# A change to a kernel

A Trainium2 kernel in raw Bass. Each change is traced through the code before it is run; then its result is given, and at the end why.

## The inputs

From the reference program:

~~~python
kernel_name = 'mk_adj_resnorm_d4_adj_r2_6dda3e'
~~~

The reference program's inputs, by name, type and shape:

~~~text
x: float32 [8, 1024, 128]
adj: int32 [8, 1024, 1024]
L0_gnn_W_a: float32 [128, 128]
L0_gnn_bias: float32 [1, 128]
L1_gnn_W: float32 [128, 128]
L1_gnn_b: float32 [128]
L1_gnn_a: float32 [64, 1]
L2_gnn_W: float32 [128, 128]
L2_gnn_a: float32 [256, 1]
L3_gnn_W: float32 [128, 128]
L3_gnn_a: float32 [256, 1]
~~~

## The kernel

This version passes the check below. Parts that the changes do not touch are left out, as marked.

~~~python
import concourse.bass as bass
from concourse import mybir
from concourse.alu_op_type import AluOpType as ALU
from contextlib import ExitStack
F32 = mybir.dt.float32
BF16 = mybir.dt.bfloat16
I32 = mybir.dt.int32
ACT = mybir.ActivationFunctionType
AX = mybir.AxisListType
MAXIMUM = bass.bass_isa.ReduceOp.max
class Signal:
    def __init__(self, semaphore, per_round):
        self.sem, self.per_round = semaphore, per_round
    def at(self, rnd, k):
        return self.sem, rnd * self.per_round + k + 1
def graph_attention_stack(nc, x_in, adj_in, w0_in, bias0_in, w1_in, b1_in, a1_in, w2_in, a2_in, w3_in, a3_in, out):
    B, N, F = x_in.shape
    P = 128
    NT = N // P
    HALF = 512
    SLOTS = 2
    ROUNDS = B // SLOTS
    NL0 = SLOTS * NT
    SLOPE0, SLOPE = 0.1, 0.2
    EPS = 1e-5
    MASKED = -float(2 ** 53)
    HEADS = {1: 4, 2: 1, 3: 1}
    DH = {l: F // HEADS[l] for l in HEADS}
    W = {0: w0_in, 1: w1_in, 2: w2_in, 3: w3_in}
    UNITS = [(1, s, h) for s in range(SLOTS) for h in range(HEADS[1])] + [(l, s, 0) for l in (2, 3) for s in range(SLOTS)]
    NU = len(UNITS)
    PREPS = [(l, s) for l in (1, 2, 3) for s in range(SLOTS)]
    NU1 = SLOTS * HEADS[1]
    RING = 10
    CRING = 8
    MRING = 3
    SRING = 8
    GRING = 2
    C1 = DH[1] + 1
    PARTS = 3
    BLOCKS_PER_BANK = 3
    x_v = x_in.rearrange("b (t p) f -> b p t f", p=P)
    out_v = out.rearrange("b (t p) f -> b p t f", p=P)
    adj_v = adj_in.rearrange("b (t p) m -> b t p m", p=P)
    ctx = ExitStack()
    with ctx:
# ... lines 47 to 64 left out
        adjT = [sb(f"adjT{s}", [P, NT, N], BF16) for s in range(SLOTS)]
        x = [sb(f"x{s}", [P, NT, F]) for s in range(SLOTS)]
        xT = [sb(f"xT{s}", [P, N]) for s in range(SLOTS)]
        h = [sb(f"h{s}", [P, NT, F]) for s in range(SLOTS)]
        v1 = [sb(f"v1_{s}", [P, NT, PARTS, HEADS[1], 2 * C1], BF16) for s in range(SLOTS)]
# ... lines 70 to 72 left out
        not_adjT = sb("not_adjT", [P, NT, N], BF16)
# ... lines 74 to 82 left out
        compared = ring[:, 0:CRING // 2, :].bitcast(BF16).rearrange("p a (b n) -> p (a b) n", b=2)
        signs = ring[:, 4:4 + SRING // 2, :].bitcast(BF16).rearrange("p a (b n) -> p (a b) n", b=2)
# ... lines 85 to 87 left out
        top = sb("top", [P, NL0])
# ... lines 89 to 108 left out
        mean_exp = [sb(f"mean_exp{s}", [P, F]) for s in range(SLOTS)]
        ps = ctx.enter_context(nc.psum_tensor("ps", [P, 8, HALF], F32))
        def banks(a, n):
            return ps[:, a:a + n, :].rearrange("p b c -> p (b c)")
        scores_ps = [banks(0, 2), banks(2, 2)]
        probT_ps = banks(4, 2)
# ... lines 115 to 120 left out
        PER_BANK = {1: 4, 2: 3, 3: 3}
# ... lines 122 to 124 left out
        def unit_block(u, it):
            l = UNITS[u][0]
            b, i = divmod(it, PER_BANK[l])
            return ps[:, UNIT_BANKS[u][b], i * COLS[l]:(i + 1) * COLS[l]]
# ... lines 129 to 144 left out
        def signal(name, per_round):
            primed.append(Signal(sem(name), per_round))
            return primed[-1]
# ... lines 148 to 151 left out
        out_done = [signal(f"out_done{s}", 16) for s in range(SLOTS)]
        mask_made = signal("mask_made", NL0)
        maskT_done = signal("maskT_done", NL0)
        adjT_made = signal("adjT_made", NL0)
        xT_done = signal("xT_done", SLOTS + len(PREPS))
        xT_made = signal("xT_made", SLOTS + len(PREPS))
        xw_done = signal("xw_done", SLOTS)
        xw_made = signal("xw_made", SLOTS)
        scores_done = signal("scores_done", NL0)
        pos_made = signal("pos_made", NL0)
        top_made = signal("top_made", NL0)
# ... lines 163 to 168 left out
        h_made = signal("h_made", 2 * SLOTS)
        mean_made = signal("mean_made", len(PREPS))
        t_made = signal("t_made", len(PREPS))
# ... lines 172 to 180 left out
        signs_made = signal("signs_made", NU1 * NT)
        compared_made = signal("compared_made", NU1 * NT)
        compared_used = signal("compared_used", NU1 * NT)
# ... lines 184 to 189 left out
        v1_made = signal("v1_made", 2 * SLOTS)
        g_nat_made = signal("g_nat_made", SLOTS)
        weights_made = signal("weights_made", (NU - NU1) * NT)
        weights_used = signal("weights_used", (NU - NU1) * NT)
        inv_made = signal("inv_made", NU - NU1)
        mean_exp_made = signal("mean_exp_made", NU - NU1)
        mean_elu_made = signal("mean_elu_made", NU - NU1)
        unit_read = signal("unit_read", NU)
        z1_made = signal("z1_made", SLOTS)
        filled = signal("filled", 3 * SLOTS)
        x_raised = signal("x_raised", 3 * SLOTS)
# ... lines 201 to 245 stand in the diff
                sp.sem_inc(s.sem, 1)
            for l in W:
                sp.dma_start(w[l][:, 0:F], W[l]).then_inc(weights_in, 16)
            sp.dma_start(bias0[:, :], bias0_in.broadcast_to([P, F])).then_inc(weights_in, 16)
            sp.dma_start(b1[:, :], b1_in.rearrange("(a f) -> a f", a=1).broadcast_to([P, F])).then_inc(weights_in, 16)
            sp.dma_start(b1_col[:, :], b1_in.rearrange("(f a) -> f a", a=1)).then_inc(weights_in, 16)
            sp.wait_ge(zeroed, 1)
            D1 = DH[1]
            for k in range(HEADS[1]):
                rows = slice(k * D1, (k + 1) * D1)
                sp.dma_start(a_row[1][rows, k * D1:k * D1 + 1], a1_in[0:D1, :]).then_inc(weights_in, 16)
                sp.dma_start(a_col[1][rows, k:k + 1], a1_in[D1:2 * D1, :]).then_inc(weights_in, 16)
            sp.dma_start(a_col[2][:, :], a2_in[0:F, :]).then_inc(weights_in, 16)
            sp.dma_start(a_row[2][:, :], a2_in[F:2 * F, :]).then_inc(weights_in, 16)
            sp.dma_start(a_row[3][:, :], a3_in[0:F, :]).then_inc(weights_in, 16)
            sp.dma_start(a_col[3][:, :], a3_in[F:2 * F, :]).then_inc(weights_in, 16)
            with sp.Fori(0, ROUNDS) as rnd:
                for n in range(NL0):
                    sp.wait_ge(*mask_made.at(rnd, max(0, n - 1)))
                    sp.dma_start(raw[:, n % 2, :], adj_v[rnd * SLOTS + n // NT, n % NT, :, :]).then_inc(adj_in_done[n % 2].sem, 16)
                    if n == 1:
# ... lines 267 to 275 stand in the diff
        @block.tensor
        def _(pe):
            T = nc.tensor
            pe.wait_ge(weights_in, 16 * WEIGHT_DMAS)
            pe.wait_ge(iota_done, 3)
            for l in HEADS:
                last = T.transpose(ps[:, 0, (l - 1) * P:l * P], w[l][:, 0:F], ident[:, :])
# ... lines 283 to 290 left out
            T.matmul(ps[:, 2, 8:9], a_row[1][:, :], b1_col[:, :], start=True, stop=True).then_inc(setup_pe, 1)
            pe.wait_ge(setup_dve, 3)
            def transpose_x(s, dst, k):
                for jt in range(NT):
                    last = T.transpose(dst[:, jt * P:(jt + 1) * P], x[s][:, jt, :], ident[:, :])
                last.then_inc(xT_done.sem, 1)
            with pe.Fori(0, ROUNDS) as rnd:
                def scores(n):
                    s, it = divmod(n, NT)
# ... lines 300 to 305 stand in the diff
                    for c in range(N // HALF):
                        cols = slice(c * HALF, (c + 1) * HALF)
                        T.matmul(dst[:, cols], h[s][:, it, :], xT[s][:, cols], start=True, stop=False)
                        last = T.matmul(dst[:, cols], identb[:, :], mask[:, n % MRING, cols], start=False, stop=True)
                    last.then_inc(scores_done.sem, 1)
# ... lines 311 to 318 stand in the diff
                def transpose_probs(n):
                    pe.wait_ge(*prob_made.at(rnd, n + 1))
# ... lines 321 to 327 stand in the diff
                def weigh_x(n):
                    pe.wait_ge(*probT_made.at(rnd, n + 1))
                    if n >= 1:
                        pe.wait_ge(*z0_made.at(rnd, n))
                    for jt in range(NT):
                        last = T.matmul(av_ps, probT[n % 2][:, jt * P:(jt + 1) * P], x[n // NT][:, jt, :], start=(jt == 0), stop=(jt == NT - 1))
                    last.then_inc(av_done.sem, 1)
                def prep_transpose(l, s):
                    i = PREPS.index((l, s))
                    pe.wait_ge(*x_made.at(rnd, 2 * (l - 1) + s + 1))
                    if i == 0:
                        pe.wait_ge(*top_made.at(rnd, NL0 - 1))
                    elif i == 1:
                        pe.wait_ge(*z0_made.at(rnd, NL0))
                        pe.wait_ge(*adjT_made.at(rnd, NL0))
# ... lines 343 to 347 left out
                def prep_features(l, s):
# ... lines 349 to 362 left out
                def prep_rows(l, s):
                    i = PREPS.index((l, s))
                    pe.wait_ge(*xT_made.at(rnd, SLOTS + i + 1))
                    if PREP_BANKS[l, s][0] == 6:
                        pe.wait_ge(*t_made.at(rnd, i + 1))
                        pe.wait_ge(*(h_made if l == 1 else v_made).at(rnd, 2 if l == 1 else 1))
                        if l == 2:
                            pe.wait_ge(*h_made.at(rnd, 3))
# ... lines 371 to 373 left out
                def link(s, half):
                    pe.wait_ge(*v1_made.at(rnd, 2 * s + 2))
                    pe.wait_ge(*adjT_made.at(rnd, (s + 1) * NT))
                    if s == 0:
                        pe.wait_ge(*probT_made.at(rnd, NL0))
                    for first, n, bank in (LINK_GROUPS[2:] if half else LINK_GROUPS[:2]):
                        if half:
                            pe.wait_ge(*links_made.at(rnd, 2 * s + 1))
                        for i in range(n):
                            for jt in range(NT):
                                for part in range(PARTS):
                                    last = T.matmul(ps[:, bank, i * HEADS[1] * C1:(i + 1) * HEADS[1] * C1],
# ... lines 386 to 409 stand in the diff
                        pe.wait_ge(*v_made.at(rnd, u - NU1 + 1))
                        if l == 2:
                            pe.wait_ge(*h_made.at(rnd, SLOTS + s + 1))
                        pe.wait_ge(*mean_made.at(rnd, PREPS.index((l, s)) + 1))
                        if u == NU1:
                            pe.wait_ge(*unit_read.at(rnd, NU1 - 1))
                            pe.wait_ge(*links_made.at(rnd, 2 * SLOTS))
                    q = (u - NU1) * NT + jt
                    pe.wait_ge(*weights_made.at(rnd, q + 1))
                    for it in range(NT):
                        first = jt == 0 and it % PER_BANK[l] == 0
# ... lines 421 to 458 stand in the diff
            for l in HEADS:
                V.memset(a_col[l][:, :], 0.0)
                V.memset(a_row[l][:, :], 0.0)
            V.memset(ones[:, :], 1.0)
# ... lines 463 to 476 left out
            with dve.Fori(0, ROUNDS) as rnd:
                steps = [0]
                def chained(instruction):
                    steps[0] += 1
                    instruction.then_inc(dve_step.sem, 1)
                    dve.wait_ge(*dve_step.at(rnd, steps[0]))
# ... lines 483 to 488 left out
                def row_top(n):
                    dve.wait_ge(*pos_made.at(rnd, n + 1))
                    dve.sem_inc(dve_passed, 1)
                    chained(V.tensor_tensor_reduce(out=pos[n % 2], in0=scores_ps[n % 2], in1=pos[n % 2], scale=1.0, scalar=-3.0e38,
                                                   op0=ALU.add, op1=ALU.max, accum_out=top[:, n:n + 1]))
                    V.tensor_scalar(empty[n // NT][:, n % NT:n % NT + 1], top[:, n:n + 1], MASKED / 2, None, ALU.is_lt)
                    V.tensor_scalar(neg_top[:, n:n + 1], top[:, n:n + 1], -1.0, None, ALU.mult).then_inc(top_made.sem, 1)
                def normalise0(n):
                    dve.wait_ge(*prob_made.at(rnd, n + 1))
                    chained(V.reciprocal(inv_total[:, n:n + 1], total[:, n:n + 1]))
# ... lines 499 to 505 stand in the diff
                    else:
                        dve.wait_ge(*x_raised.at(rnd, SLOTS * (l - 1) + s + 1))
                    if l > 1:
# ... lines 509 to 517 stand in the diff
                            chained(V.tensor_tensor(x[s][:, :, :], tmp[s][:, :, :], x[s][:, :, :], ALU.add))
                        else:
                            chained(V.scalar_tensor_tensor(out=x[s][:, :, :], in0=tmp[s][:, :, :], scalar=1.0, in1=x[s][:, :, :], op0=ALU.min, op1=ALU.add))
                    for it in range(NT):
                        last = V.bn_stats(stats[s][:, it, :], x[s][:, it, :])
                    chained(last)
                    dve.sem_inc(dve_passed, 1)
                    for it in range(NT):
                        last = V.bn_aggr(mean_var[s][:, it, :], stats[s][:, it, :])
                    last.then_inc(var_made.sem, 1)
                def norm(l, s):
# ... lines 529 to 533 left out
                    last.then_inc(x_made.sem, 1)
                def terms(l, s):
# ... lines 536 to 549 left out
                def mean(l, s):
# ... lines 551 to 557 left out
                def mean_elu(l, s):
# ... lines 559 to 563 left out
                def offsets(l, s):
# ... lines 565 to 571 left out
                def values(l, s):
# ... lines 573 to 587 left out
                def read1(u):
# ... lines 589 to 598 left out
                    last.then_inc(unit_read.sem, 1)
                    dve.wait_ge(*unit_read.at(rnd, u + 1))
# ... lines 601 to 606 left out
                def read(u):
                    l, s, k = UNITS[u]
                    if l == 1:
                        return read1(u)
                    dve.wait_ge(*weights_used.at(rnd, (u - NU1 + 1) * NT))
                    sums = den[u % 2]
                    for first, n, src in bank_groups(u):
                        last = V.scalar_tensor_tensor(out=sums[:, first:first + n], in0=empty[s][:, first:first + n], scalar=float(N),
# ... lines 615 to 620 stand in the diff
                            dve.wait_ge(*high_made.at(rnd, i + 1))
                            V.tensor_tensor(v_rest[i][:, :, :, :], v_rest[i][:, :, :, :], v1[s][:, :, 0, :, i * C1:(i + 1) * C1],
                                            ALU.subtract).then_inc(rest_made.sem, 1)
                def lowest(l, s):
                    if s == 0:
                        for i in range(2):
                            dve.wait_ge(*middle_made.at(rnd, i + 1))
                            V.tensor_tensor(v1[s][:, :, 2, :, i * C1:(i + 1) * C1], v_rest[i][:, :, :, :], v1[s][:, :, 1, :, i * C1:(i + 1) * C1],
                                            ALU.subtract).then_inc(v1_made.sem, 1)
                def weights(u, jt):
                    l, s, k = UNITS[u]
                    if jt == 0:
                        dve.wait_ge(*g_spread.at(rnd, u - NU1 + 1))
                        dve.wait_ge(*ed_made.at(rnd, PREPS.index((l, s)) + 1))
                    q = (u - NU1) * NT + jt
                    if q >= RING:
                        dve.wait_ge(*weights_used.at(rnd, q - RING + 1))
                    elif q >= RING - CRING // 2:
                        dve.wait_ge(*compared_used.at(rnd, NU1 * NT))
                    elif q < SRING // 2:
# ... lines 641 to 647 stand in the diff
                    if n + 1 < NL0:
                        make_mask(n + 1)
                    if n < NL0:
                        row_top(n)
                    if n >= 3:
                        normalise0(n - 3)
# ... lines 654 to 679 stand in the diff
            S = nc.scalar
            with act.Fori(0, ROUNDS) as rnd:
                def copy_xT(i, s, src):
                    act.wait_ge(*xT_done.at(rnd, i + 1))
                    if i < SLOTS:
                        act.wait_ge(*weights_used.at(rnd, 0))
                        S.activation(xT[s][:, :], src, ACT.Copy).then_inc(xT_made.sem, 1)
                    else:
                        S.activation(xT[s][:, :], src, ACT.Copy, accum_out=x_sum[s][:, 0:1]).then_inc(xT_made.sem, 1)
                        act.wait_ge(*xT_made.at(rnd, i + 1))
                        S.activation(x_sum_wide[s][:, :], ones[:, :], ACT.Copy, scale=x_sum[s][:, 0:1]).then_inc(x_sum_made.sem, 1)
                def copy_adjT(n):
                    act.wait_ge(*maskT_done.at(rnd, n + 1))
                    s, it = divmod(n, NT)
                    S.activation(adjT[s][:, :, it * P:(it + 1) * P], maskT_ps.rearrange("p (t i) -> p t i", t=NT), ACT.Copy,
                                 bias=1.0, scale=-1.0 / MASKED).then_inc(adjT_made.sem, 1)
# ... lines 696 to 700 left out
                def exponential(n):
                    act.wait_ge(*top_made.at(rnd, n + 1))
                    if n >= 2:
                        act.wait_ge(*probT_done.at(rnd, n - 1))
                    S.activation(prob[n % 2], pos[n % 2], ACT.Exp, bias=neg_top[:, n:n + 1], accum_out=total[:, n:n + 1]).then_inc(prob_made.sem, 1)
                def copy_probT(n):
# ... lines 707 to 709 left out
                    S.activation(probT[n % 2], probT_ps, ACT.Copy).then_inc(probT_made.sem, 1)
                def read(u):
                    l, s, k = UNITS[u]
                    if l > 1:
                        act.wait_ge(*inv_made.at(rnd, u - NU1 + 1))
                        for it in range(NT):
                            last = S.activation(z[s][:, it, :], unit_block(u, it)[:, 0:F], ACT.Copy, scale=den[u % 2][:, it:it + 1])
                        last.then_inc(unit_read.sem, 1)
                def norm(l, s):
                    if l > 1:
                        act.wait_ge(*rstd_made.at(rnd, SLOTS * l + s + 1))
# ... lines 721 to 726 stand in the diff
                def exp_z(l, s):
                    if l == 0:
                        act.wait_ge(*z0_made.at(rnd, (s + 1) * NT))
                    else:
                        act.wait_ge(*unit_read.at(rnd, UNITS.index((l, s, 0)) + 1))
                        act.wait_ge(*filled.at(rnd, PREPS.index((l, s)) + 1))
                        act.wait_ge(*x_raised.at(rnd, PREPS.index((l, s)) + 1))
                    S.activation(tmp[s][:, :, :], z[s][:, :, :], ACT.Exp).then_inc(z_exp.sem, 1)
                def transposed(l, s):
                    copy_xT(SLOTS + PREPS.index((l, s)), s, prep_ps[l, s])
                def offsets(l, s):
# ... lines 738 to 743 left out
                    S.activation(d_w[s][:, :, 0:H], t_off[s][:, :, 0:H], ACT.Exp, scale=SLOPE).then_inc(ed_made.sem, 1)
                    if l == 1:
                        S.activation(g_nat[s][:, :, 0:H], t_off[s][:, :, H:2 * H], ACT.Exp, scale=-(1.0 - SLOPE)).then_inc(g_nat_made.sem, 1)
                def part(l, s, k):
# ... lines 748 to 751 left out
                def high(l, s):
                    part(l, s, 0)
                def middle(l, s):
                    part(l, s, 1)
                def parts(l, s):
# ... lines 757 to 762 left out
                def spread(l, s):
# ... lines 764 to 768 left out
                    else:
# ... lines 770 to 773 left out
                        else:
                            act.wait_ge(*weights_made.at(rnd, (u - GRING - NU1 + 1) * NT))
                        S.activation(g_wide[:, u % GRING, :], prep_ps[l, s], ACT.Relu, bias=t_max[s][:, 0:1]).then_inc(rows_read.sem, 1)
                        act.wait_ge(*rows_read.at(rnd, i + 1))
                        S.activation(g_wide[:, u % GRING, :], g_wide[:, u % GRING, :], ACT.Exp, scale=-(1.0 - SLOPE)).then_inc(g_spread.sem, 1)
                def sign(u, jt):
                    l, s, k = UNITS[u]
                    q = u * NT + jt
                    if jt == 0:
                        act.wait_ge(*g_wide_made.at(rnd, u + 1))
                    if q == 0:
                        act.wait_ge(*probT_done.at(rnd, NL0))
                        act.wait_ge(*top_made.at(rnd, NL0))
                    if q >= SRING:
                        act.wait_ge(*compared_made.at(rnd, q - SRING + 1))
                    S.activation(signs[:, q % SRING, :], g_wide[:, u % GRING, :], ACT.Sign, bias=t[s][:, jt, k:k + 1]).then_inc(signs_made.sem, 1)
                def copy_links(s, half):
                    act.wait_ge(*links_done.at(rnd, 2 * s + half + 1))
                    if s == 1 and half == 0:
                        act.wait_ge(*unit_read.at(rnd, HEADS[1]))
# ... lines 794 to 809 stand in the diff
                        positive(n)
                    if 2 <= n < NL0 + 2:
                        copy_probT(n - 2)
# ... lines 813 to 827 stand in the diff
            G.memset(ident[:, :], 0.0)
            G.memset(identb[:, :], 0.0).then_inc(iota_done, 1)
            pool.wait_ge(iota_done, 1)
            G.affine_select(out=ident[:, :], in_=ident[:, :], compare_op=ALU.not_equal, fill=1.0, base=0, pattern=[[-1, P]],
                            channel_multiplier=1).then_inc(iota_done, 1)
            G.affine_select(out=identb[:, :], in_=identb[:, :], compare_op=ALU.not_equal, fill=1.0, base=0, pattern=[[-1, P]],
                            channel_multiplier=1).then_inc(iota_done, 1)
            with pool.Fori(0, ROUNDS) as rnd:
                steps = [0]
                def chained(instruction):
                    steps[0] += 1
                    instruction.then_inc(pool_step.sem, 1)
                    pool.wait_ge(*pool_step.at(rnd, steps[0]))
                def top(l, s):
                    pool.wait_ge(*t_made.at(rnd, PREPS.index((l, s)) + 1))
# ... lines 843 to 847 left out
                def wide(u):
# ... lines 849 to 857 left out
                def fill(l, s):
# ... lines 859 to 877 left out
                def residual(l, s):
                    pool.wait_ge(*var_made.at(rnd, 2 * l + s + 1))
                    pool.sem_inc(pool_passed, 1)
                    if l > 1:
                        G.tensor_scalar(shift[s][:, :], mean_var[s][:, :, 0], -1.0, None, ALU.mult)
                    chained(G.tensor_scalar(rstd[s][:, :], mean_var[s][:, :, 1], EPS, None, ALU.add))
                    made = G.tensor_tensor(rstd[s][:, :], rstd[s][:, :], minus_half[:, :], ALU.pow)
                    if l > 1:
                        chained(made)
                        made = G.tensor_tensor(shift[s][:, :], shift[s][:, :], rstd[s][:, :], ALU.mult)
                    made.then_inc(rstd_made.sem, 1)
                    pool.wait_ge(*rstd_made.at(rnd, 2 * l + s + 1))
                    pool.sem_inc(pool_passed, 1)
                def rest(l, s):
# ... lines 892 to 896 left out
                def lowest(l, s):
                    if s == 1:
                        for i in range(2):
                            pool.wait_ge(*middle_made.at(rnd, 2 * s + i + 1))
                            G.tensor_tensor(v1[s][:, :, 2, :, i * C1:(i + 1) * C1], v_rest[i][:, :, :, :], v1[s][:, :, 1, :, i * C1:(i + 1) * C1],
                                            ALU.subtract).then_inc(v1_made.sem, 1)
                        pool.wait_ge(*v1_made.at(rnd, 2 * s + 2))
                        pool.sem_inc(pool_passed, 1)
                TAIL_STEPS = {"top": top, "rest": rest, "lowest": lowest, "wide": wide, "fill": fill, "residual": residual}
                for n in range(NL0 + 3):
# ... lines 907 to 920 stand in the diff
    import numpy as _np
    import concourse.bacc as _bacc
    from concourse import mybir as _mybir
    from concourse.bass_utils import run_bass_kernel_spmd as _run
    nc = _bacc.Bacc("TRN2", target_bir_lowering=False, num_devices=1)
    arrays, args = {}, []
    for name in _INS:
        a = _np.ascontiguousarray(inputs[name])
        arrays[f"in_{name}_dram"] = a
        args.append(nc.dram_tensor(f"in_{name}_dram", a.shape, _mybir.dt.from_np(a.dtype), kind="ExternalInput").ap())
    x = inputs["x"]
    args.append(nc.dram_tensor("out_0_dram", x.shape, _mybir.dt.from_np(_np.dtype("float32")), kind="ExternalOutput").ap())
# ... lines 933 to 935 left out
~~~

## The check

Each version is built for the chip and then run in the instruction-level simulator with its race detector on. The run must end, and the outputs must be finite and agree with the reference within bounds. A version can fail by a data race, a semaphore race, a deadlock, NaN or inf, wrong values, a read of memory that it has not written, or a refusal by the build. The simulator fills memory that was never written with NaN and refuses most reads of bytes that still belong to an earlier tile.

## Change 1, to the kernel above

~~~diff
--- before.py
+++ after.py
@@ -201,45 +201,69 @@
         z_exp = signal("z_exp", 3 * SLOTS)
         var_made = signal("var_made", 4 * SLOTS)
         rstd_made = signal("rstd_made", 4 * SLOTS)
+        x_gained = signal("x_gained", 4 * SLOTS)
         x_made = signal("x_made", 4 * SLOTS)
-        ACT_STEPS, POOL_STEPS, DVE_STEPS = 0, 4 * SLOTS + 2 * 2 * SLOTS, 106
+        ACT_STEPS, POOL_STEPS, DVE_STEPS = 0, 4 * SLOTS + 2 * 2 * SLOTS, 98
         dve_step, pool_step = signal("dve_step", DVE_STEPS), signal("pool_step", POOL_STEPS)
         EXP_INDEX = {(0, 0): 0, (0, 1): 1, (2, 0): 2, (2, 1): 3, (3, 0): 4, (3, 1): 5}
         dve_passed, pool_passed = sem("dve_passed"), sem("pool_passed")
         block = ctx.enter_context(nc.Block())
-        TAIL = {
-            0: {0: [("wide", 1)], 1: [("middle", 1, 0), ("lowest", 1, 0), ("fill", 1, 0)], 3: [("exp_z", 0, 1), ("residual", 0, 1)],
-                6: [("norm", 0, 1)], 7: [("links", 0, 0)]},
-            1: {0: [("wide", 2)], 2: [("links", 0, 1)], 4: [("read", 0)], 5: [("transpose", 1, 1)], 7: [("terms", 1, 1), ("top", 1, 1)]},
-            2: {0: [("wide", 3)], 1: [("offsets", 1, 1), ("values", 1, 1), ("mean", 1, 1), ("high", 1, 1), ("rest", 1, 1)], 3: [("read", 1)],
-                6: [("middle", 1, 1), ("lowest", 1, 1)]},
-            3: {0: [("spread", 1, 1), ("wide", 4)], 1: [("fill", 1, 1)], 3: [("read", 2)]},
-            4: {0: [("wide", 5)], 3: [("read", 3), ("residual", 1, 0)], 6: [("norm", 1, 0), ("links", 1, 0)]},
-            5: {0: [("wide", 6)], 2: [("links", 1, 1)], 4: [("read", 4), ("transpose", 2, 0)]},
-            6: {0: [("wide", 7)], 3: [("read", 5), ("terms", 2, 0), ("top", 2, 0)],
-                5: [("offsets", 2, 0), ("values", 2, 0), ("mean", 2, 0)]},
-            7: {0: [("parts", 2, 0), ("mean_exp", 2, 0), ("mean_elu", 2, 0), ("fill", 2, 0)], 2: [("spread", 2, 0)], 3: [("read", 6)]},
-        }
-        L0_TAIL = {11: [("exp_z", 0, 0)], 12: [("residual", 0, 0)], 13: [("norm", 0, 0)],
-                   16: [("transpose", 1, 0), ("terms", 1, 0), ("top", 1, 0)],
+        L0_TAIL = {11: [("exp_z", 0, 0)], 12: [("gain", 0, 0), ("residual", 0, 0)], 13: [("norm", 0, 0)],
+                   16: [("copy_xT", 1, 0), ("terms", 1, 0), ("top", 1, 0)],
                    17: [("spread", 1, 0), ("wide", 0), ("offsets", 1, 0), ("values", 1, 0), ("mean", 1, 0)], 18: [("high", 1, 0), ("rest", 1, 0)]}
-        def prepare(l, s):
-            return [("transpose", l, s), ("features", l, s), ("rows", l, s), ("terms", l, s), ("top", l, s), ("offsets", l, s),
-                    ("spread", l, s), ("values", l, s), ("mean", l, s), ("parts", l, s), ("mean_exp", l, s),
-                    ("mean_elu", l, s), ("fill", l, s)]
         def tiles(name, u, first, end):
             return [(name, u, jt) for jt in range(first, end)]
-        FINISH = ([("read", 7), ("residual", 1, 1)] + tiles("weights", 8, 0, 3) + tiles("weigh", 8, 0, 3) + [("norm", 1, 1)]
-                  + prepare(2, 1)[:3] + tiles("weights", 8, 3, 6) + tiles("weigh", 8, 3, 6) + prepare(2, 1)[3:]
-                  + tiles("weights", 8, 6, 8) + tiles("weigh", 8, 6, 8)
-                  + tiles("weights", 9, 0, 8) + tiles("weigh", 9, 0, 8)
-                  + [("read", 8), ("exp_z", 2, 0), ("residual", 2, 0), ("norm", 2, 0)] + prepare(3, 0)
-                  + [("read", 9), ("exp_z", 2, 1), ("residual", 2, 1)] + tiles("weights", 10, 0, 2) + tiles("weigh", 10, 0, 2)
-                  + [("norm", 2, 1)] + prepare(3, 1)[:3] + tiles("weights", 10, 2, 5) + tiles("weigh", 10, 2, 5) + prepare(3, 1)[3:]
-                  + tiles("weights", 10, 5, 8) + tiles("weigh", 10, 5, 8)
-                  + tiles("weights", 11, 0, 8) + tiles("weigh", 11, 0, 8)
-                  + [("read", 10), ("exp_z", 3, 0), ("residual", 3, 0), ("norm", 3, 0)]
-                  + [("read", 11), ("exp_z", 3, 1), ("residual", 3, 1), ("norm", 3, 1)])
+        PE_ORDER = [
+            *tiles("weigh_compared", 0, 0, 3), ("link", 0, 0), *tiles("weigh_compared", 0, 3, 6), ("link", 0, 1),
+            *tiles("weigh_compared", 0, 6, 8), ("transpose", 1, 1), *tiles("weigh_compared", 1, 0, 5), ("features", 1, 1),
+            *tiles("weigh_compared", 1, 5, 8), *tiles("weigh_compared", 2, 0, 3), ("rows", 1, 1), *tiles("weigh_compared", 2, 3, 8),
+            *tiles("weigh_compared", 3, 0, 8), *tiles("weigh_compared", 4, 0, 3), ("link", 1, 0), *tiles("weigh_compared", 4, 3, 8),
+            ("link", 1, 1), *tiles("weigh_compared", 5, 0, 3), ("transpose", 2, 0), *tiles("weigh_compared", 5, 3, 8),
+            *tiles("weigh_compared", 6, 0, 2), ("features", 2, 0), *tiles("weigh_compared", 6, 2, 8), *tiles("weigh_compared", 7, 0, 1),
+            ("rows", 2, 0), *tiles("weigh_compared", 7, 1, 8), *tiles("weigh", 8, 0, 4), ("transpose", 2, 1), ("features", 2, 1),
+            ("rows", 2, 1), *tiles("weigh", 8, 4, 8), *tiles("weigh", 9, 0, 6), ("transpose", 3, 0), ("features", 3, 0),
+            *tiles("weigh", 9, 6, 8), ("rows", 3, 0), *tiles("weigh", 10, 0, 4), ("transpose", 3, 1), ("features", 3, 1), ("rows", 3, 1),
+            *tiles("weigh", 10, 4, 8), *tiles("weigh", 11, 0, 8),
+        ]
+        DVE_ORDER = [
+            ("not_adjacent", 0), *tiles("compare", 0, 0, 2), ("lowest", 1, 0), *tiles("compare", 0, 2, 4), ("gain", 0, 1),
+            ("residual", 0, 1), *tiles("compare", 0, 4, 7), ("norm", 0, 1), *tiles("compare", 0, 7, 8), *tiles("compare", 1, 0, 5),
+            ("read", 0), *tiles("compare", 1, 5, 8), ("terms", 1, 1), *tiles("compare", 2, 0, 2), ("offsets", 1, 1), ("values", 1, 1),
+            ("mean", 1, 1), *tiles("compare", 2, 2, 4), ("read", 1), *tiles("compare", 2, 4, 8), *tiles("compare", 3, 0, 4), ("read", 2),
+            *tiles("compare", 3, 4, 8), ("not_adjacent", 1), *tiles("compare", 4, 0, 4), ("read", 3), ("gain", 1, 0), ("residual", 1, 0),
+            *tiles("compare", 4, 4, 7), ("norm", 1, 0), *tiles("compare", 4, 7, 8), *tiles("compare", 5, 0, 5), ("read", 4),
+            *tiles("compare", 5, 5, 8), *tiles("compare", 6, 0, 4), ("read", 5), ("terms", 2, 0), *tiles("compare", 6, 4, 6),
+            ("offsets", 2, 0), ("values", 2, 0), ("mean", 2, 0), *tiles("compare", 6, 6, 8), *tiles("compare", 7, 0, 1),
+            ("mean_elu", 2, 0), *tiles("compare", 7, 1, 4), ("read", 6), *tiles("compare", 7, 4, 8), ("read", 7), ("gain", 1, 1),
+            ("residual", 1, 1), *tiles("weights", 8, 0, 3), ("norm", 1, 1), *tiles("weights", 8, 3, 6), ("terms", 2, 1),
+            ("offsets", 2, 1), ("values", 2, 1), ("mean", 2, 1), ("mean_elu", 2, 1), *tiles("weights", 8, 6, 8),
+            *tiles("weights", 9, 0, 5), ("read", 8), ("gain", 2, 0), *tiles("weights", 9, 5, 6), ("residual", 2, 0),
+            *tiles("weights", 9, 6, 8), ("terms", 3, 0), ("offsets", 3, 0), ("values", 3, 0), ("mean", 3, 0), ("mean_elu", 3, 0),
+            *tiles("weights", 10, 0, 4), ("read", 9), ("gain", 2, 1), ("residual", 2, 1), *tiles("weights", 10, 4, 6), ("terms", 3, 1),
+            ("offsets", 3, 1), ("values", 3, 1), ("mean", 3, 1), ("mean_elu", 3, 1), *tiles("weights", 10, 6, 8),
+            *tiles("weights", 11, 0, 5), ("read", 10), ("gain", 3, 0), ("residual", 3, 0), *tiles("weights", 11, 5, 8), ("read", 11),
+            ("gain", 3, 1), ("residual", 3, 1),
+        ]
+        ACT_ORDER = [
+            *tiles("sign", 0, 0, 2), ("middle", 1, 0), *tiles("sign", 0, 2, 4), ("exp_z", 0, 1), *tiles("sign", 0, 4, 8),
+            *tiles("sign", 1, 0, 2), ("links", 0, 0), *tiles("sign", 1, 2, 5), ("links", 0, 1), *tiles("sign", 1, 5, 7),
+            ("copy_xT", 1, 1), *tiles("sign", 1, 7, 8), *tiles("sign", 2, 0, 3), ("offsets", 1, 1), ("high", 1, 1),
+            *tiles("sign", 2, 3, 7), ("middle", 1, 1), *tiles("sign", 2, 7, 8), *tiles("sign", 3, 0, 1), ("spread", 1, 1),
+            *tiles("sign", 3, 1, 8), *tiles("sign", 4, 0, 8), *tiles("sign", 5, 0, 2), ("links", 1, 0), *tiles("sign", 5, 2, 5),
+            ("links", 1, 1), *tiles("sign", 5, 5, 6), ("copy_xT", 2, 0), *tiles("sign", 5, 6, 8), *tiles("sign", 6, 0, 7),
+            ("offsets", 2, 0), *tiles("sign", 6, 7, 8), *tiles("sign", 7, 0, 2), ("parts", 2, 0), ("mean_exp", 2, 0),
+            *tiles("sign", 7, 2, 5), ("spread", 2, 0), *tiles("sign", 7, 5, 8), ("copy_xT", 2, 1), ("offsets", 2, 1), ("spread", 2, 1),
+            ("mean_exp", 2, 1), ("parts", 2, 1), ("read", 8), ("exp_z", 2, 0), ("norm", 2, 0), ("copy_xT", 3, 0), ("offsets", 3, 0),
+            ("spread", 3, 0), ("mean_exp", 3, 0), ("read", 9), ("exp_z", 2, 1), ("norm", 2, 1), ("copy_xT", 3, 1), ("offsets", 3, 1),
+            ("spread", 3, 1), ("mean_exp", 3, 1), ("read", 10), ("exp_z", 3, 0), ("norm", 3, 0), ("read", 11), ("exp_z", 3, 1),
+            ("norm", 3, 1),
+        ]
+        POOL_ORDER = [
+            ("wide", 1), ("lowest", 1, 0), ("fill", 1, 0), ("residual", 0, 1), ("wide", 2), ("top", 1, 1), ("wide", 3), ("rest", 1, 1),
+            ("lowest", 1, 1), ("wide", 4), ("fill", 1, 1), ("wide", 5), ("residual", 1, 0), ("wide", 6), ("top", 2, 0), ("wide", 7),
+            ("fill", 2, 0), ("residual", 1, 1), ("top", 2, 1), ("fill", 2, 1), ("residual", 2, 0), ("top", 3, 0), ("fill", 3, 0),
+            ("residual", 2, 1), ("top", 3, 1), ("fill", 3, 1), ("residual", 3, 0), ("residual", 3, 1),
+        ]
         @block.sync
         def _(sp):
             for s in primed:
@@ -267,9 +291,6 @@
                         for s in range(SLOTS):
                             sp.wait_ge(*out_done[s].at(rnd, 0))
                             sp.dma_start(x[s][:, :, :], x_v[rnd * SLOTS + s, :, :, :]).then_inc(x_in_done[s].sem, 16)
-                for s in range(SLOTS):
-                    sp.wait_ge(*x_made.at(rnd, 6 + s + 1))
-                    sp.dma_start(out_v[rnd * SLOTS + s, :, :, :], x[s][:, :, :]).then_inc(out_done[s].sem, 16)
             for s in range(SLOTS):
                 sp.wait_ge(*out_done[s].at(0, ROUNDS * out_done[s].per_round))
         WEIGHT_DMAS = 7 + 2 * HEADS[1] + 4
@@ -300,6 +321,8 @@
                     dst = scores_ps[n % 2]
                     if it == 0:
                         pe.wait_ge(*xw_made.at(rnd, s + 1))
+                    if n == 1:
+                        pe.wait_ge(*xT_made.at(rnd, SLOTS))
                     if n >= 2:
                         pe.wait_ge(*top_made.at(rnd, n - 1))
                     pe.wait_ge(*mask_made.at(rnd, n + 1))
@@ -311,8 +334,6 @@
                 def transpose_mask(n):
                     if n >= 1:
                         pe.wait_ge(*adjT_made.at(rnd, n))
-                    else:
-                        pe.wait_ge(*xw_made.at(rnd, SLOTS))
                     for jt in range(NT):
                         last = T.transpose(maskT_ps[:, jt * P:(jt + 1) * P], mask[:, n % MRING, jt * P:(jt + 1) * P], identb[:, :])
                     last.then_inc(maskT_done.sem, 1)
@@ -321,7 +342,7 @@
                     if n >= 1:
                         pe.wait_ge(*probT_made.at(rnd, n))
                     else:
-                        pe.wait_ge(*xw_made.at(rnd, 1))
+                        pe.wait_ge(*xw_made.at(rnd, SLOTS))
                     for jt in range(NT):
                         last = T.transpose(probT_ps[:, jt * P:(jt + 1) * P], prob[n % 2][:, jt * P:(jt + 1) * P], ident[:, :])
                     last.then_inc(probT_done.sem, 1)
@@ -386,24 +407,25 @@
                                                     adjT[s][:, jt, (first + i) * P:(first + i + 1) * P], v1[s][:, jt, part, :, C1:2 * C1],
                                                     start=(jt == 0 and part == 0), stop=(jt == NT - 1 and part == PARTS - 1))
                     last.then_inc(links_done.sem, 1)
-                def unit1(u, after):
+                def weigh_compared(u, jt):
                     l, s, k = UNITS[u]
-                    pe.wait_ge(*v1_made.at(rnd, 2 * s + 2))
-                    if u >= 2:
-                        pe.wait_ge(*unit_read.at(rnd, u - 1))
-                    elif u == 1:
-                        pe.wait_ge(*top_made.at(rnd, NL0))
-                    for jt in range(NT):
-                        q = u * NT + jt
-                        pe.wait_ge(*compared_made.at(rnd, q + 1))
-                        for it in range(NT):
-                            for part in range(PARTS):
-                                first = jt == 0 and part == 0 and it % PER_BANK[1] == 0
-                                last = T.matmul(unit_block(u, it), compared[:, q % CRING, it * P:(it + 1) * P], v1[s][:, jt, part, k, :],
-                                                start=first, stop=(jt == NT - 1 and part == PARTS - 1), skip_group_check=True)
-                        last.then_inc(compared_used.sem, 1)
-                        for f, a in after.get(jt, []):
-                            f(*a)
+                    if jt == 0:
+                        pe.wait_ge(*v1_made.at(rnd, 2 * s + 2))
+                        if u >= 2:
+                            pe.wait_ge(*unit_read.at(rnd, u - 1))
+                        elif u == 1:
+                            pe.wait_ge(*top_made.at(rnd, NL0))
+                            pe.wait_ge(*t_made.at(rnd, 1))
+                            pe.wait_ge(*h_made.at(rnd, 1))
+                            pe.wait_ge(*mean_made.at(rnd, 1))
+                    q = u * NT + jt
+                    pe.wait_ge(*compared_made.at(rnd, q + 1))
+                    for it in range(NT):
+                        for part in range(PARTS):
+                            first = jt == 0 and part == 0 and it % PER_BANK[1] == 0
+                            last = T.matmul(unit_block(u, it), compared[:, q % CRING, it * P:(it + 1) * P], v1[s][:, jt, part, k, :],
+                                            start=first, stop=(jt == NT - 1 and part == PARTS - 1), skip_group_check=True)
+                    last.then_inc(compared_used.sem, 1)
                 def weigh(u, jt):
                     l, s, k = UNITS[u]
                     if jt == 0:
@@ -421,38 +443,34 @@
                         last = T.matmul(unit_block(u, it), ring[:, (q + CRING // 2) % RING, it * P:(it + 1) * P], v[s][:, jt, :],
                                         start=first, stop=(jt == NT - 1), skip_group_check=True)
                     last.then_inc(weights_used.sem, 1)
-                for s in range(SLOTS):
+                def start(s):
                     pe.wait_ge(*x_in_done[s].at(rnd, 16))
                     if s == 0:
                         pe.wait_ge(*unit_read.at(rnd, 0))
                     transpose_x(s, scores_ps[s], s)
-                for s in range(SLOTS):
                     pe.wait_ge(*xT_made.at(rnd, s + 1))
+                    if s == 1:
+                        pe.wait_ge(*xw_made.at(rnd, 1))
                     for c in range(N // HALF):
-                        last = T.matmul(banks(4 + 2 * s, 2)[:, c * HALF:(c + 1) * HALF], w[0][:, :], xT[s][:, c * HALF:(c + 1) * HALF], start=True, stop=True)
+                        last = T.matmul(probT_ps[:, c * HALF:(c + 1) * HALF], w[0][:, :], xT[s][:, c * HALF:(c + 1) * HALF], start=True, stop=True)
                     last.then_inc(xw_done.sem, 1)
+                start(0)
                 for n in range(NL0 + 3):
                     if n < NL0:
                         scores(n)
                         transpose_mask(n)
+                    if n == 0:
+                        start(1)
                     if 2 <= n < NL0 + 2:
                         transpose_probs(n - 2)
                     if n >= 3:
                         weigh_x(n - 3)
                     for step in {15: [prep_transpose], 16: [prep_features, prep_rows]}.get(n, []):
                         step(1, 0)
-                unit1(0, {2: [(link, (0, 0))], 5: [(link, (0, 1))], 7: [(prep_transpose, (1, 1))]})
-                unit1(1, {4: [(prep_features, (1, 1))]})
-                unit1(2, {2: [(prep_rows, (1, 1))]})
-                unit1(3, {})
-                unit1(4, {2: [(link, (1, 0))], 7: [(link, (1, 1))]})
-                unit1(5, {2: [(prep_transpose, (2, 0))]})
-                unit1(6, {1: [(prep_features, (2, 0))]})
-                unit1(7, {0: [(prep_rows, (2, 0))]})
-                steps = {"weigh": weigh, "transpose": prep_transpose, "features": prep_features, "rows": prep_rows}
-                for name, *args in FINISH:
-                    if name in steps:
-                        steps[name](*args)
+                steps = {"weigh": weigh, "weigh_compared": weigh_compared, "link": link, "transpose": prep_transpose,
+                         "features": prep_features, "rows": prep_rows}
+                for name, *args in PE_ORDER:
+                    steps[name](*args)
         @block.vector
         def _(dve):
             V = nc.vector
@@ -499,7 +517,7 @@
                     dve.wait_ge(*av_done.at(rnd, n + 1))
                     V.scalar_tensor_tensor(out=z[n // NT][:, n % NT, :], in0=av_ps, scalar=inv_total[:, n:n + 1], in1=bias0[:, :],
                                            op0=ALU.mult, op1=ALU.add).then_inc(z0_made.sem, 1)
-                def residual(l, s):
+                def gain(l, s):
                     if l == 0:
                         dve.wait_ge(*z0_made.at(rnd, (s + 1) * NT))
                         dve.wait_ge(*av_done.at(rnd, (s + 1) * NT))
@@ -509,9 +527,13 @@
                         dve.wait_ge(*unit_read.at(rnd, UNITS.index((l, s, 0)) + 1))
                     if l == 1:
                         dve.wait_ge(*z1_made.at(rnd, s + 1))
-                        chained(V.tensor_tensor(x[s][:, :, :], z[s][:, :, :], x[s][:, :, :], ALU.add))
+                        gained = V.tensor_tensor(x[s][:, :, :], z[s][:, :, :], x[s][:, :, :], ALU.add)
                     else:
-                        chained(V.scalar_tensor_tensor(out=x[s][:, :, :], in0=z[s][:, :, :], scalar=0.0, in1=x[s][:, :, :], op0=ALU.max, op1=ALU.add))
+                        gained = V.scalar_tensor_tensor(out=x[s][:, :, :], in0=z[s][:, :, :], scalar=0.0, in1=x[s][:, :, :], op0=ALU.max, op1=ALU.add)
+                    gained.then_inc(x_gained.sem, 1)
+                def residual(l, s):
+                    dve.wait_ge(*x_gained.at(rnd, SLOTS * l + s + 1))
+                    if l != 1:
                         dve.wait_ge(*z_exp.at(rnd, EXP_INDEX[l, s] + 1))
                         if l == 0:
                             chained(V.tensor_scalar(tmp[s][:, :, :], tmp[s][:, :, :], 1.0, -1.0, ALU.min, ALU.add))
@@ -615,6 +637,18 @@
                                                       in1=src[:, :, F], op0=ALU.mult, op1=ALU.add)
                     chained(last)
                     V.reciprocal(sums[:, :], sums[:, :]).then_inc(inv_made.sem, 1)
+                def not_adjacent(s):
+                    dve.wait_ge(*adjT_made.at(rnd, (s + 1) * NT))
+                    dve.wait_ge(*compared_made.at(rnd, s * HEADS[1] * NT))
+                    for jt in range(NT):
+                        last = V.tensor_scalar(not_adjT[:, jt, :], adjT[s][:, jt, :], 0.5, None, ALU.is_lt)
+                    chained(last)
+                def compare(u, jt):
+                    q = u * NT + jt
+                    dve.wait_ge(*signs_made.at(rnd, q + 1))
+                    if q >= CRING:
+                        dve.wait_ge(*compared_used.at(rnd, q - CRING + 1))
+                    V.tensor_tensor(compared[:, q % CRING, :], signs[:, q % SRING, :], not_adjT[:, jt, :], ALU.is_gt).then_inc(compared_made.sem, 1)
                 def rest(l, s):
                     if s == 0:
                         for i in range(2):
@@ -641,7 +675,7 @@
                         dve.wait_ge(*compared_made.at(rnd, NU1 * NT))
                     V.scalar_tensor_tensor(out=ring[:, (q + CRING // 2) % RING, :], in0=g_wide[:, u % GRING, :], scalar=e_w[s][:, jt, 0:1],
                                            in1=adjT[s][:, jt, :], op0=ALU.max, op1=ALU.mult).then_inc(weights_made.sem, 1)
-                TAIL_STEPS = {"residual": residual, "norm": norm, "terms": terms, "mean": mean, "mean_elu": mean_elu, "rest": rest, "lowest": lowest,
+                TAIL_STEPS = {"not_adjacent": not_adjacent, "compare": compare, "gain": gain, "residual": residual, "norm": norm, "terms": terms, "mean": mean, "mean_elu": mean_elu, "rest": rest, "lowest": lowest,
                               "offsets": offsets, "values": values, "read": read, "weights": weights}
                 make_mask(0)
                 for n in range(NL0 + 3):
@@ -654,26 +688,8 @@
                     for name, *args in L0_TAIL.get(n, []):
                         if name in TAIL_STEPS:
                             TAIL_STEPS[name](*args)
-                for u in range(NU1):
-                    l, s, k = UNITS[u]
-                    if k == 0:
-                        dve.wait_ge(*adjT_made.at(rnd, (s + 1) * NT))
-                        dve.wait_ge(*compared_made.at(rnd, u * NT))
-                        for jt in range(NT):
-                            last = V.tensor_scalar(not_adjT[:, jt, :], adjT[s][:, jt, :], 0.5, None, ALU.is_lt)
-                        chained(last)
-                    for jt in range(NT):
-                        q = u * NT + jt
-                        dve.wait_ge(*signs_made.at(rnd, q + 1))
-                        if q >= CRING:
-                            dve.wait_ge(*compared_used.at(rnd, q - CRING + 1))
-                        V.tensor_tensor(compared[:, q % CRING, :], signs[:, q % SRING, :], not_adjT[:, jt, :], ALU.is_gt).then_inc(compared_made.sem, 1)
-                        for name, *args in TAIL[u].get(jt, []):
-                            if name in TAIL_STEPS:
-                                TAIL_STEPS[name](*args)
-                for name, *args in FINISH:
-                    if name in TAIL_STEPS:
-                        TAIL_STEPS[name](*args)
+                for name, *args in DVE_ORDER:
+                    TAIL_STEPS[name](*args)
                 assert steps[0] == DVE_STEPS, steps[0]
         @block.scalar
         def _(act):
@@ -721,6 +737,9 @@
                         for it in range(NT):
                             last = S.activation(x[s][:, it, :], x[s][:, it, :], ACT.Identity, scale=rstd[s][:, it:it + 1], bias=shift[s][:, it:it + 1])
                         last.then_inc(x_made.sem, 1)
+                    if l == 3:
+                        act.wait_ge(*x_made.at(rnd, SLOTS * l + s + 1))
+                        act.dma_start(out_v[rnd * SLOTS + s, :, :, :], x[s][:, :, :]).then_inc(out_done[s].sem, 16)
                 def mean_exponential(l, s):
                     act.wait_ge(*mean_made.at(rnd, PREPS.index((l, s)) + 1))
                     S.activation(mean_exp[s][:, :], h_mean[s][:, :], ACT.Exp).then_inc(mean_exp_made.sem, 1)
@@ -794,16 +813,18 @@
                     for first, n, bank in (LINK_GROUPS[2:] if half else LINK_GROUPS[:2]):
                         last = S.activation(linked[:, first:first + n, :], ps[:, bank, 0:n * HEADS[1] * C1].rearrange("p (t c) -> p t c", t=n), ACT.Copy)
                     last.then_inc(links_made.sem, 1)
-                TAIL_STEPS = {"exp_z": exp_z, "transpose": transposed, "offsets": offsets, "parts": parts, "spread": spread,
+                TAIL_STEPS = {"sign": sign, "exp_z": exp_z, "copy_xT": transposed, "offsets": offsets, "parts": parts, "spread": spread,
                               "links": copy_links, "high": high, "middle": middle, "read": read, "norm": norm, "mean_exp": mean_exponential}
-                for s in range(SLOTS):
+                def start(s):
                     copy_xT(s, s, scores_ps[s])
-                for s in range(SLOTS):
                     act.wait_ge(*xw_done.at(rnd, s + 1))
-                    S.activation(h[s][:, :, :], banks(4 + 2 * s, 2).rearrange("p (t f) -> p t f", f=F), ACT.Copy, scale=SLOPE0).then_inc(xw_made.sem, 1)
+                    S.activation(h[s][:, :, :], probT_ps.rearrange("p (t f) -> p t f", f=F), ACT.Copy, scale=SLOPE0).then_inc(xw_made.sem, 1)
+                start(0)
                 for n in range(NL0 + 3):
                     if n < NL0:
                         copy_adjT(n)
+                    if n == 1:
+                        start(1)
                     if 1 <= n < NL0 + 1:
                         exponential(n - 1)
                     if n < NL0:
@@ -813,15 +834,8 @@
                     for name, *args in L0_TAIL.get(n, []):
                         if name in TAIL_STEPS:
                             TAIL_STEPS[name](*args)
-                for u in range(NU1):
-                    for jt in range(NT):
-                        sign(u, jt)
-                        for name, *args in TAIL[u].get(jt, []):
-                            if name in TAIL_STEPS:
-                                TAIL_STEPS[name](*args)
-                for name, *args in FINISH:
-                    if name in TAIL_STEPS:
-                        TAIL_STEPS[name](*args)
+                for name, *args in ACT_ORDER:
+                    TAIL_STEPS[name](*args)
         @block.gpsimd
         def _(pool):
             G = nc.gpsimd
@@ -907,14 +921,8 @@
                     for name, *args in L0_TAIL.get(n, []):
                         if name in TAIL_STEPS:
                             TAIL_STEPS[name](*args)
-                for u in range(NU1):
-                    for jt in sorted(TAIL[u]):
-                        for name, *args in TAIL[u][jt]:
-                            if name in TAIL_STEPS:
-                                TAIL_STEPS[name](*args)
-                for name, *args in FINISH:
-                    if name in TAIL_STEPS:
-                        TAIL_STEPS[name](*args)
+                for name, *args in POOL_ORDER:
+                    TAIL_STEPS[name](*args)
                 assert steps[0] == POOL_STEPS, steps[0]
 _INS = ["x", "adj", "L0_gnn_W_a", "L0_gnn_bias", "L1_gnn_W", "L1_gnn_b", "L1_gnn_a", "L2_gnn_W", "L2_gnn_a", "L3_gnn_W", "L3_gnn_a"]
 def kernel(**inputs):
~~~

### Trace

1. Hunks in diff order.
   - Signals: `x_gained` (4*SLOTS) is added and `DVE_STEPS` goes from 106 to 98. `TAIL`, `prepare` and `FINISH` are replaced by `PE_ORDER`, `DVE_ORDER`, `ACT_ORDER` and `POOL_ORDER`. `L0_TAIL` gains `gain` and renames `transpose` to `copy_xT`.
   - Sync: the output DMAs leave the `sp` queue.
   - PE `scores`: a wait on `xT_made` at n == 1. `transpose_mask`: the n == 0 wait on `xw_made` is dropped. `transpose_probs(0)`: now waits `xw_made` SLOTS.
   - PE: `unit1` becomes `weigh_compared(u, jt)`, with three more waits for u == 1. The startup becomes `start(s)`, both slots using `probT_ps` (banks 4-5), with `start(1)` placed inside the n loop.
   - DVE: `residual` splits into `gain` and `residual`; `not_adjacent` and `compare` become functions.
   - ACT: `norm` at l == 3 issues the output DMA; `start(s)` is split, with `start(1)` at n == 1.
   - Pool: runs `POOL_ORDER`.

2. Semaphore numbering. `at(rnd, k)` gives `rnd * per_round + k + 1`, and each semaphore in `primed` gets `sp.sem_inc(s.sem, 1)`. In round 0, `at(0, k)` therefore means k real increments since the priming. `at(rnd, 0)` means that all earlier rounds are complete.

3. Does the step count hold? The old `residual` ran eight times (four layers, two slots) and had one `chained` around the gain. The new `gain` uses `gained.then_inc(x_gained.sem, 1)` instead, so eight chained steps go: 106 - 8 = 98. `not_adjacent` keeps its one chained step for each slot. The assertion is satisfied.

4. Is the `x_gained` order right? The wait is for `SLOTS * l + s + 1`. The gains run (0,0) from `L0_TAIL`, then (0,1), (1,0), (1,1), (2,0), (2,1), (3,0), (3,1). Slot (2,0) needs 5 and is the fifth gain. Each wait names its own producer, and the total of 8 equals `per_round`.

5. Names in the order lists. ACT's entries sign, middle, exp_z, links, copy_xT, offsets, high, spread, parts, mean_exp, read and norm all stand in its dictionary. So do the DVE, Pool and PE entries in theirs. `("parts", 3, s)` is gone; the body of `parts` is left out, so its effect for layer 3 cannot be read. `h_made` has 2*SLOTS increments, and `weigh` waits for its second pair only if l == 2, which fits a step that does nothing for layer 3.

6. Output DMA. ACT waits `x_made` at 7 or 8, then issues the store with +16 on `out_done[s]`. SP's next load waits `out_done[s].at(rnd, 0)`, so it follows the full 16. Each slot has its own semaphore, which fits the DMA page of the Trainium skill: only the full count says that the data has landed.

7. PE startup, round 0. `start(0)` waits x and `unit_read`, transposes into `scores_ps[0]` (banks 0-1) and raises `xT_done` to 1 real increment. It then waits `xT_made` 1 and writes `probT_ps`, raising `xw_done` to 1. At n = 0, `scores(0)` waits `xw_made` 1 and `mask_made` 1, then `transpose_mask(0)` raises `maskT_done` to 1. Next comes `if n == 0: start(1)`: it transposes into `scores_ps[1]`, raises `xT_done` to 2, and stops at `pe.wait_ge(*xT_made.at(rnd, s + 1))` with s = 1. It needs two real increments of `xT_made`.

8. ACT startup, round 0. `start(0)` runs `copy_xT(0, 0, scores_ps[0])` and raises `xT_made` to 1, waits `xw_done` 1, writes `h[0]` and raises `xw_made` to 1. At n = 0, `copy_adjT(0)` waits `maskT_done` 1, which PE gives in step 7, and raises `adjT_made` to 1. `positive(0)` follows; its body is left out, but it is issued before anything at n = 1.

9. Does ACT reach the second x copy before PE needs it? At n = 1 the code order on ACT is:
   - `if n < NL0: copy_adjT(n)`
   - `if n == 1: start(1)`

   `copy_adjT(1)` begins with `act.wait_ge(*maskT_done.at(rnd, n + 1))`, which asks for two real increments of `maskT_done`. Only `last.then_inc(maskT_done.sem, 1)` in `transpose_mask` supplies them, once per call. The second call is `transpose_mask(1)`, in PE's n = 1 trip.

10. Closing the loop. PE's n = 1 trip comes after the whole of `start(1)`, which PE issues in trip 0. PE stands in `start(1)` at `xT_made` 2. The second increment comes only from `copy_xT(1, 1, scores_ps[1])` in ACT's `start(1)`, behind `copy_adjT(1)`. ACT stands at `maskT_done` 2. So PE waits for ACT's `xT_made`, and ACT waits for PE's `maskT_done`.

11. Can anything else meet either wait? Among the printed lines, `xT_made` is incremented only in `copy_xT`. Later calls through `transposed` are further down ACT's stream. Priming is already counted in `at`. The 64-deep PE queue does not help: by the tensor engine page of the Trainium skill, only LDWEIGHTS is pulled ahead and matmuls stay in program order. The blocked wait also stands in front of the later transposes in PE's stream. With N >= HALF and P = 128, NL0 is at least 8, so both trips at n = 1 exist. The cycle depends on no timing.

12. Remaining places, briefly. Sharing `probT_ps` between slots is guarded: `start(1)` waits `xw_made` 1 before it overwrites, and `transpose_probs(0)` waits `xw_made` 2. `transpose_mask(0)` no longer follows a use of banks 6-7 by the startup, and the earlier `unit_read.at(rnd, 0)` wait stands in front of it. `scores(1)` into banks 2-3 waits `xT_made` SLOTS, so the copy out of those banks has ended. No conflict shows before the stop.

13. Weighing. The step count, the gain order and the moved store all hold. The startup has a certain two-engine cycle in the first round: PE in `start(1)` on `xT_made` 2, ACT in `copy_adjT(1)` on `maskT_done` 2. Any race further on would lie behind it. The forecast is a deadlock near the start of round 0.

Verdict before the run: it deadlocks (chance of passing: 2 in 100).

### Result

The version deadlocked.

~~~text
DeadlockException: Deadlock detected!
simulate(): machine quiescent with 6 timeline(s) still parked — deadlock:
  Core 0: ACT waits for PE, PE waits for ACT.
  The program has branches, so an instruction said to be still to come may never run.
  Core 0: ACT is stuck at I-5268 (Activation, kernel.py:710): maskT_done (Sem112) is 2 and must be >= 3. PE I-353 (Matmult, kernel.py:338) adds 1 on each pass of its loop, and PE is stuck in that loop at I-366; 15 more instructions would add to it.
  Core 0: PE is stuck at I-366 (EventSemaphore, just before kernel.py:455): xT_made (Sem115) is 2 and must be >= 3. ACT I-5250 (Activation, kernel.py:702) adds 1 on each pass of its loop, and ACT is stuck in that loop at I-5268; 7 more instructions would add to it.
  Core 0: DVE is stuck at I-3728 (EventSemaphore, just before kernel.py:510): pos_made (Sem119) is 2 and must be >= 3. ACT I-5264 (Activation, kernel.py:716) adds 1 on each pass of its loop, and ACT is stuck in that loop at I-5268; 15 more instructions would add to it.
  Core 0: PL is stuck at I-6018 (EventSemaphore, just before kernel.py:897): var_made (Sem160) is 1 and must be >= 2. DVE I-4009 (BNStatsAggregate, kernel.py:548) would add 1, but comes 175 instructions after I-3728, where DVE is stuck; 7 more instructions would add to it.
  Core 0: SP is stuck at I-6339 (FusedRegOps, just before kernel.py:289): mask_made (Sem111) is 4 and must be >= 5. DVE I-3704 (TensorScalarPtr, kernel.py:506) adds 1 on each pass of its loop, and DVE is stuck in that loop at I-3728; 15 more instructions would add to it.
~~~

## Trying a fix

Step 10 found this cycle: ACT at maskT_done (2, needs 3), PE at xT_made (2, needs 3), each count including the priming one. ACT must run its slot-1 startup in trip 0, after `copy_adjT(0)`, matching PE's placement; moving PE's later would block `scores(1)`.

~~~diff
--- before.py
+++ after.py
@@ -824,5 +824,5 @@
                     if n < NL0:
                         copy_adjT(n)
-                    if n == 1:
+                    if n == 0:
                         start(1)
                     if 1 <= n < NL0 + 1:
~~~

ACT now copies slot 1's transpose before asking for the second mask transpose, so PE gets `xT_made` 2, issues the slot-1 product and reaches trip 1. ACT's wait on `xw_done` 2 needs only `xw_made` 1, already given. No counts change. The risk is a fault the stop hid: an early `raw` load, a shared bank, or an order list that meets a left-out body. The printed waits look consistent, so a pass is likelier than not. Chance of passing: 80 in 100.

The patched version passed the check.

The run confirms that the check accepts the moved call; the patched version was not run on a chip. It cures the fault. `positive(0)` now stands behind `start(1)` in ACT's stream. "ACT must run its slot-1 startup in trip 0" is too strong: trip 1 ahead of `copy_adjT(1)` also breaks the cycle. "needs only `xw_made` 1" leaves out `x_in_done[1]` and `xT_made` 2.

## Why change 1 failed

The deciding rule comes from the code: each engine meets the waits of its own stream in program order, and neither producer can be reached. Before the change, the startup of both slots stood ahead of the loop over n on PE and on ACT, so no mask transpose came between the two copies. A chip would hang too; the Trainium skill's page on debugging hangs lists an unsatisfiable set of semaphore waits as a cause.

The trace in hindsight. The forecast was right, and by the real cause. Steps 9 and 10 decided it: they name both waits, both missing producers and the order that closes the cycle. The real counts of 1 in steps 7 and 8 agree with the message once priming is added.

Step 8 relied on the left-out body of `positive`; `pos_made` at 2 shows that its first call ran. Step 5 left the missing `("parts", 3, s)` open on unseen lines, and step 12 spoke of banks 6-7 partly from left-out declarations. The failing run stops too early to settle those; the passing run of the patched version shows only that the check accepts them.

To carry over. When a startup block is moved into software-pipelined loops on two engines, write both streams side by side for the first trips. For each wait, find its producer and the waits ahead of that producer in its own stream. There must be no chain of these that leads back to the first wait, that is, none whose own producer is issued behind it.
